# A change to a kernel

A Trainium2 kernel in raw Bass for eight cores. Each change is traced through the code before it is run; then its result is given, and at the end why.

## The inputs

From the reference program:

~~~python
kernel_name = 'mk_decoder_preln_d1_seqx_r4_3db0e2'
~~~

The reference program's inputs, by name, type and shape, before any split over the cores:

~~~text
x: float32 [8, 512, 512]
ctx_2048: float32 [8, 64, 512]
itok_BxS_0_1023: int32 [8, 512]
L0_attn_wq: float32 [512, 512]
L0_attn_wk: float32 [512, 256]
L0_attn_wv: float32 [512, 256]
L0_attn_wo: float32 [512, 512]
L0_xattn_W_kvc: float32 [512, 128]
L0_xattn_W_dq: float32 [512, 192]
L0_xattn_W_uq: float32 [192, 2048]
L0_xattn_W_qr: float32 [192, 1024]
L0_xattn_W_uk: float32 [128, 2048]
L0_xattn_W_kr: float32 [128, 64]
L0_xattn_W_uv: float32 [128, 2048]
L0_xattn_W_o: float32 [2048, 512]
L0_ffn_w_gate: float32 [2048, 512]
L0_ffn_w_up: float32 [2048, 512]
L0_ffn_w_down: float32 [512, 2048]
~~~

## The kernel

This version passes the check below. Parts that the changes do not touch are left out, as marked.

~~~python
from contextlib import ExitStack
import concourse.bass as bass
from concourse import mybir
P = 128
F32 = mybir.dt.float32
F32R = mybir.dt.float32r
BF16 = mybir.dt.bfloat16
F8 = mybir.dt.float8e4
I32 = mybir.dt.int32
ALU = mybir.AluOpType
ACT = mybir.ActivationFunctionType
AX = mybir.AxisListType
NCORES = 8
S, D = 512, 512
NT, KC = S // P, D // P
H, G, HD = 16, 8, 32
HP = H // 2
LK, KVC, QC, R = 64, 128, 192, 64
QH = QC // 2
# ... lines 20 to 23 left out
MAGIC = 12582912.0
SELF_SCALE = float(HD) ** -0.5
X_SCALE = float(P + R) ** -0.5
C512 = float(D) ** -0.5
# ... lines 28 to 43 stand in the diff
HIDDEN_BANK = [[4, 5, 6, 7], [4, 5, 6, 7], [4, 5, 6, 7], [2, 3, 4, 5]]
DOWN_T_BANK = [[2, 3], [2, 3], [0, 6], [0, 6]]
# ... lines 46 to 52 stand in the diff
smax_ps smax nms nmt_ps nmt st_ps probs low_sum high_sum pv den at wo_ps x1
dq_ps qc qc_lo wqr_hi wqr_lo ak_hi ak_lo vp_hi vp_lo xr_ps xcs sc_ps masked centred xexp xden xprob pt_ps ptx ptx_lo xo_ps x2 maskt ks_ones
had_ps fsc gdiag fround fint fintT_ps fintT gate_ps up_ps sg silu hid
xt_lo low_half high_half hid_sum hid_diff had2_ps f2sc f2round f2int
f2int_tail f2intT_ps f2intT f2intT_tail down_ps y dve_step pool_step
""".split()
def block_kernel(nc, x, seg, ctxT, wq, wk, wv, wo, wkvc, wdq, wuqT, wqr, wuk, wkr2, wkrs2, wuv, wox,
                 gateT, upT, downT, had, rope_self, rope_cross, krope, iota, ident, out):
    ctx = ExitStack()
    with ctx:
# ... lines 63 to 69 left out
        def place(name, shape, dt, offset=None):
            size = {F32: 4, F32R: 4, I32: 4, BF16: 2, F8: 1}[dt]
            for n in shape[1:]:
                size *= n
            return nc.alloc_sbuf_tensor_at(name, shape, dt, offset=room(size) if offset is None else offset)
        A_W = room(16384)
        wq_sb = place("wq_sb", [P, KC, D], F32, A_W)
        wk_sb = place("wk_sb", [P, KC, G * HD], F32, A_W + 8192)
# ... lines 78 to 81 left out
        A_ROT = room(16384)
        rot = place("rot", [P, 4, S], F32, A_ROT)
        parts = place("parts", [P, 4, S], F32R, A_ROT + 8192)
        had_sb = place("had_sb", [P, KC, D], F32R, A_ROT)
# ... lines 86 to 105 left out
        negsplit = place("negsplit", [P, 2, NT, H], F32R)
        xmax = place("xmax", [P, NT, H], F32)
        xsum = place("xsum", [P, NT, H], F32)
        xrec = place("xrec", [P, NT, H], F32)
# ... lines 110 to 116 left out
        kvT = place("kvT", [P, LK], F32)
        A_Q, A_K, A_V, A_P, A_XT, A_XN = (room(n) for n in (32768, 16384, 4096, 16384, 8192, 4096))
        A_VP = room(16384)
        A_AK = room(8192)
        ak0 = place("ak0", [QH, H * LK], F32, A_AK)
        ak1 = place("ak1", [QH, H * LK], F32, A_AK + 4096)
        kd = place("kd", [P, 2, P], F32)
        A_ST = room(32768)
        wst = place("wst", [P, KC * F], F32, A_ST)
        gate_w = place("gate_w", [P, KC, F], F8)
        A_UP = room(8192)
        up_w = place("up_w", [P, KC, F], F8, A_UP)
        qs = place("qs", [P, H, S], F32R, A_Q)
        ks = place("ks", [P, G, S], F32R, A_K)
# ... lines 131 to 136 stand in the diff
        xq_lo = place("xq_lo", [P, KC, S], F32R, A_AK)
        wq_hi = place("wq_hi", [P, KC, D], F32R, A_ST + 16384)
        wq_lo = place("wq_lo", [P, KC, D], F32R, A_ST + 24576)
        aT = place("aT", [P, KC, S], F32, A_XT)
        xn = place("xn", [P, 2, D], F32, A_XN)
        rows = place("rows", [H, S], F32R, A_XN)
        rcp = place("rcp", [P, S], F32, A_XN + 2048)
        vp = place("vp", [P, HP, D], F32, A_VP)
        ctxT_sb = place("ctxT_sb", [P, KC, LK], F32, A_VP)
        wkvc_sb = place("wkvc_sb", [P, KC, KVC], F32, A_VP + 1024)
        wkr_sb = place("wkr_sb", [P, 2, P], F32, A_VP + 3072)
        krope_sb = place("krope_sb", [P, 4, LK], F32, A_VP + 4096)
# ... lines 149 to 157 stand in the diff
        ex = place("ex", [P, 2, H, LK], F32, A_Q + 16384)
        ptx = [place(f"ptx{n}", [P, HP, P], F32R, (A_Q + 24576, A_W + 12288)[n]) for n in range(2)]
        ptx_lo = [place(f"ptx_lo{n}", [P, HP, P], F32R, A_XT + 4096 * n) for n in range(2)]
        qc = [place(f"qc{m}", [QH, S], F32R, A_Q + 28672 + 2048 * m) for m in range(2)]
        qc_lo = [place(f"qc_lo{m}", [QH, S], F32R, A_V + 2048 * m) for m in range(2)]
        wqr_hi = [place(f"wqr_hi{m}", [QH, H * R], F32R, A_K + 4096 * m) for m in range(2)]
        wqr_lo = [place(f"wqr_lo{m}", [QH, H * R], F32R, A_W + 8192 + 4096 * m) for m in range(2)]
        ak_hi = [place(f"ak_hi{m}", [QH, H * LK], F32R, A_W + 4096 * m) for m in range(2)]
        ak_lo = [place(f"ak_lo{m}", [QH, H * LK], F32R, A_AK + 4096 * m) for m in range(2)]
        vp_hi = place("vp_hi", [P, HP, D], F32R, A_P)
        vp_lo = place("vp_lo", [P, HP, D], F32R, A_VP)
        ropex_sb = place("ropex_sb", [P, 2, S], F32, A_K + 8192)
        xT3 = place("xT3", [P, KC, P], F32R, A_K + 12288)
        fv = place("fv", [P, D], F32, A_K + 14336)
        xT3_lo = place("xT3_lo", [P, KC, P], F32R, A_V)
        fq = place("fq", [P, D], BF16, A_V + 2048)
# ... lines 174 to 176 left out
        sg = place("sg", [P, 2, 512], F32, A_Q + 8192)
        sgate = place("sgate", [P, 2, 512], F32, A_Q + 12288)
        hid = [place(f"hid{n}", [P, FC, P], F32, (A_P, A_K, A_ST)[n]) for n in range(3)]
        hid_b = [place(f"hid_b{n}", [P, FC, P], F32, (A_P + 8192, A_Q + 16384)[n]) for n in range(2)]
        fv2 = place("fv2", [P, F], F32, A_Q)
        f2q = place("f2q", [P, 2, F], BF16, A_VP)
        f2qT = place("f2qT", [P, FC, P], BF16, A_Q + 28672)
        ps = ctx.enter_context(nc.psum_tensor("ps", [P, 8, 512], F32))
        sems = {n: ctx.enter_context(nc.semaphore(n)) for n in SEMAPHORES}
# ... lines 186 to 198 left out
        def _(sp):
            def load(name, *pairs):
                for dst, src in pairs:
                    sp.dma_start(dst, src).then_inc(sems[name], 16)
            def load_ffn(n, quarters=range(4)):
                w = (gateT, upT, downT)[n].rearrange("(c p) n -> p c n", p=P)
                to = wst[:, :].rearrange("p (c n) -> p c n", n=w.shape[2])
                for quarter in quarters:
                    if n:
                        sp.wait_ge(sems["ternary"], 4 * n + quarter - 3)
# ... lines 209 to 218 stand in the diff
                    for c in range(3):
                        if kinds[c] != kind:
                            continue
# ... lines 222 to 228 stand in the diff
            load("in_wk", (wk_sb[:, :, :], wk.rearrange("(c p) n -> p c n", p=P)))
            load("in_wq", (wq_sb[:, :, :], wq.rearrange("(c p) n -> p c n", p=P)))
            load("in_rope", (rope_sb[:, :, :], rope_self))
            load("in_ctx", (ctxT_sb[:, :, :], ctxT.rearrange("(c p) n -> p c n", p=P)),
                 (wkvc_sb[:, :, :], wkvc.rearrange("(c p) n -> p c n", p=P)),
                 (wkr_sb[:, 0, :], wkr2), (wkr_sb[:, 1, :], wkrs2), (krope_sb[:, :, :], krope))
            load("in_wv", (wv_sb[:, :, :], wv.rearrange("(c p) n -> p c n", p=P)))
            load("in_seg", (seg_i[:, :], seg))
# ... lines 237 to 265 stand in the diff
            load("in_wqr", (wqr0[:, :], wqr[0:QH, :]), (wqr1[:, :], wqr[QH:QC, :]))
            sp.wait_ge(sems["st_ps"], 2 * H)
            load("in_rope_x", (ropex_sb[:, :, :], rope_cross))
            load_ffn(2)
            for t in range(NT):
                sp.wait_ge(sems["y"], t + 1)
                sp.dma_start(out[t * P:(t + 1) * P, :], xcur[:, t, :]).then_inc(sems["store"], 16)
            sp.wait_ge(sems["store"], 16 * NT)
        @block.tensor
        def _(pe):
# ... lines 276 to 291 left out
            def warm_up(count, b):
                take(b)
                for _ in range(count):
                    pe.matmul(ps[:, b, 0:P], ones[:, :], ones[:, :], start=True, stop=True)
            def project_keys(odd, half):
# ... lines 297 to 323 left out
            def rotary_keys():
                pe.wait_ge(sems["kv"], 1)
                for v in range(2):
                    mm = pe.matmul(ps[:, 1, v * LK:(v + 1) * LK], wkr_sb[:, v, :], kvT[:, :], start=True, stop=True)
                mm.then_inc(sems["kr_ps"], 1)
                reader[1] = ("kr", 1)
            def by_heads(w, name, half, b, heads=range(8)):
                if 0 in heads:
                    pe.wait_ge(sems["in_wuk" if name == "kT" else "in_wuv"], 16)
                    take(b)
                for u in heads:
                    mm = pe.matmul(ps[:, b, u * LK:(u + 1) * LK], w[:, 8 * half + u, :], kvT[:, :], start=True, stop=True)
                if 7 in heads:
                    mm.then_inc(sems[name + "_ps"], 1)
                    reader[b] = (name, half + 1)
            def keys_of_latent_queries(half, m, heads):
                lo, hi = ((0, QH), (QH, QC))[m]
                if heads == 0:
                    pe.wait_ge(sems["in_wuqT"], 16)
                    pe.wait_ge(sems["kT"], half + 1)
                    take(m)
                for u in range(4 * heads, 4 * heads + 4):
                    h = 8 * half + u
                    mm = pe.matmul(ps[0:hi - lo, m, u * LK:(u + 1) * LK], wuqT_sb[:, h, lo:hi], kT[:, h, :],
                                   start=True, stop=True)
                if heads:
                    mm.then_inc(sems["ak_ps"], 1)
                    reader[m] = ("ak", 2 * half + m + 1)
# ... lines 352 to 361 stand in the diff
            def sum_weights(n):
                pe.wait_ge(sems["wabs"], 4 * n + 4)
                b = TOTAL_BANK[n]
                take(b)
                pe.matmul(ps[:, b, 0:4], ones[:, :], wabs[:, n, :], start=True, stop=True).then_inc(sems["wtot_ps"], 1)
                reader[b] = ("wtot", n + 1)
            def values(t, chunks=range(KC)):
# ... lines 369 to 372 left out
                for c in chunks:
                    mm = pe.matmul(ps[:, b, 0:G * HD], xT[:, c, t * P:(t + 1) * P], wv_sb[:, c, :],
# ... lines 375 to 378 left out
            def scores_for_max(n):
                h, t, b0 = MAX_JOBS[n]
                take(b0, b0 + 1)
                for u in range(2):
                    mm = pe.matmul(ps[:, b0 + u, :], qs[0:96, h + u, t * P:(t + 1) * P], ks[0:96, h // 2, :],
# ... lines 384 to 386 left out
            def maxima_to_rows(hg):
                pe.wait_ge(sems["nms"], hg + 1)
# ... lines 389 to 413 left out
            def denominators(c, part=0, parts=1):
                b = WEIGHED[c] + 1
                if part == 0:
                    take(b)
                    pe.wait_ge(sems["low_sum"], 2 * c + (2 if parts == 1 else 1))
                    pe.wait_ge(sems["high_sum"], 2 * c + (2 if parts == 1 else 1))
# ... lines 420 to 468 left out
            def cross_scores(t):
# ... lines 470 to 472 left out
                for hb in range(2):
# ... lines 474 to 478 left out
                    for u in range(4):
                        p = 4 * hb + u
                        pe.wait_ge(sems["xcs"], HP * (t // 2) + p + 1)
# ... lines 482 to 496 left out
            def cross_out(t, pairs=range(HP)):
                b = 2 + t % 2
                if 0 in pairs:
# ... lines 500 to 502 left out
                    pe.wait_ge(sems["vp_lo"], HP)
# ... lines 504 to 564 left out
            def ffn_down(t):
                if t == 0:
                    pe.wait_ge(sems["ternary"], 12)
# ... lines 568 to 576 left out
            warm_up(12, 7)
            pe.wait_ge(sems["in_ident"], 16)
            for t in range(NT):
                transposes_of_xn(t, t % 2)
                if t < 2:
                    warm_up(2, 7)
# ... lines 583 to 585 left out
            for odd in range(2):
                project_keys(odd, 1)
            latent_context()
            project(1)
            rotary_keys()
            project(2)
            for half in range(2):
# ... lines 593 to 618 stand in the diff
            scores(0)
            scores(1)
            for j in range(0, 2 * H, 2):
                if j + 2 == H:
                    pe.wait_ge(sems["rows_in"], 64)
                if j + 2 < 2 * H:
                    scores(j + 2)
                    scores(j + 3)
                if j == MAXIMA_AT:
                    maxima_to_rows(1)
# ... lines 629 to 634 stand in the diff
                    denominators(KC - 1, (j - 2 * H + 6) // 2, 3)
            pe.wait_ge(sems["in_wo"], 16)
            pe.wait_ge(sems["at"], KC - 1)
            for t in range(2):
# ... lines 639 to 646 left out
            pe.wait_ge(sems["in_wdq"], 16)
# ... lines 648 to 650 left out
            pe.wait_ge(sems["in_wqr"], 32)
            rope_queries(0)
            latent_queries(1)
            sum_weights(1)
# ... lines 655 to 669 left out
            pe.wait_ge(sems["in_had"], 16)
# ... lines 671 to 677 left out
            pe.wait_ge(sems["ternary"], 8)
# ... lines 679 to 695 left out
        def _(act):
            def copy_out(name, k, to, b, cols=512):
                act.wait_ge(sems[name + "_ps"], k)
                act.copy(to, ps[0:to.shape[0], b, 0:cols]).then_inc(sems[name], 1)
            def evacuate_xt(n, b, to):
                act.wait_ge(sems["xt_ps"], n + 1)
# ... lines 702 to 711 stand in the diff
                w = ternary_w[n][:, :, :].rearrange("p c n -> p (c n)")[:, cols]
                act.activation(w, wst[:, cols], ACT.Sign, saturate=False).then_inc(sems["signs"], 1)
            def sums(n, quarter):
                act.wait_ge(sems["signs"], 4 * n + quarter + 1)
                cols = slice(F * quarter, F * (quarter + 1))
                act.activation(wst[:, cols], wst[:, cols], ACT.Abs, accum_out=wabs[:, n, quarter:quarter + 1]
                               ).then_inc(sems["wabs"], 1)
            def signs_and_sums(n, quarter):
                signs(n, quarter)
                sums(n, quarter)
            def values(t):
                act.wait_ge(sems["v_ps"], t + 1)
                act.copy(vw[:, t, :], ps[:, t % 2, 0:G * HD]).then_inc(sems["vw"], 1)
            def maxima(hg):
                act.wait_ge(sems["nmt_ps"], hg + 1)
                if hg:
                    act.wait_ge(sems["rows_in"], 32)
                act.copy(rows[:, :], ps[0:H, 0, :]).then_inc(sems["nmt"], 1)
# ... lines 730 to 791 left out
            def ffn_int2T(t):
                for half in range(2) if t < 2 else (0,):
# ... lines 794 to 796 left out
                    act.copy(f2qT[:, 8 * half:8 * half + 8, :].rearrange("p c q -> p (c q)"),
                             ps[:, DOWN_T_BANK[t][half], :].bitcast(BF16)).then_inc(sems["f2intT"], 1)
            act.wait_ge(sems["in_ident"], 16)
            act.copy(ident_b[:, :], ident_f[:, :]).then_inc(sems["ident_b"], 1)
            for t in range(NT):
                q = slice(t * P, (t + 1) * P)
                evacuate_xt(t, t % 2, xT[:, :, q])
                act.wait_ge(sems["xt"], t + 1)
                act.copy(xq_hi[:, :, q], xT[:, :, q]).then_inc(sems["xq_hi"], 1)
            act.wait_ge(sems["in_wq"], 16)
            for half in range(2):
                cols = slice(256 * half, 256 * half + 256)
                act.copy(wq_hi[:, :, cols], wq_sb[:, :, cols]).then_inc(sems["wq_hi"], 1)
            copy_out("kv", 1, kvT[:, :], 7, LK)
            high_parts(0)
# ... lines 812 to 846 stand in the diff
            for m in range(2):
                act.copy(wqr_hi[m][:, :], (wqr0, wqr1)[m][:, :]).then_inc(sems["wqr_hi"], 1)
            signs_and_sums(1, 2)
            for half in range(2):
                for t in (2 * half, 2 * half + 1):
                    evacuate_xt(4 + t, 4 + t % 2, xT[:, :, t * P:(t + 1) * P])
                if half:
                    act.wait_ge(sems["wo_ps"], NT)
                    for m in range(2):
                        act.copy(ak_hi[m][:, :], (ak0, ak1)[m][:, :]).then_inc(sems["ak_hi"], 1)
                    signs_and_sums(1, 3)
                for m in range(2):
                    act.wait_ge(sems["dq_ps"], 2 * half + m + 1)
                    act.copy(qc[m][:, 256 * half:256 * half + 256], ps[0:QH, 6 + m, 0:256]).then_inc(sems["qc"], 1)
            for p in range(HP):
                act.copy(vp_hi[:, p, :], vp[:, p, :]).then_inc(sems["vp_hi"], 1)
            act.wait_ge(sems["den"], KC)
            signs_and_sums(2, 0)
            cross_exp(0)
            signs_and_sums(2, 1)
            cross_exp(1)
            signs_and_sums(2, 2)
# ... lines 869 to 898 left out
        def _(dve):
# ... lines 900 to 915 left out
            def context_keys():
# ... lines 917 to 924 left out
                for v in range(2):
                    for u in range(2):
                        q = slice(64 * u, 64 * u + 64)
                        dve.tensor_tensor(kd[q, v, q], ktmp[q, 2 * v, :], ktmp[q, 2 * v + 1, :], ALU.add
                                          ).then_inc(sems["kd"], 1)
            def thresholds(n):
                dve.wait_ge(sems["wtot_ps"], n + 1)
                dve.tensor_reduce(wsum[:, n:n + 1], ps[:, TOTAL_BANK[n], 0:4], AX.X, ALU.add).then_inc(sems["wtot"], 1)
                dve.wait_ge(sems["wtot"], n + 1)
                step(dve.tensor_scalar(wsc[:, n:n + 1], wsum[:, n:n + 1], 1.0 / (F * D), EPS, ALU.mult, ALU.max))
                settle()
                step(dve.tensor_scalar(wthr[:, n:n + 1], wsc[:, n:n + 1], 0.5, None, ALU.mult))
                settle()
            def ternary(n, quarter):
                cols = slice(F * quarter, F * (quarter + 1))
                w = ternary_w[n][:, :, :].rearrange("p c n -> p (c n)")[:, cols]
                dve.scalar_tensor_tensor(w, wst[:, cols], wthr[:, n:n + 1], w, ALU.is_gt, ALU.mult, saturate=False
                                         ).then_inc(sems["ternary"], 1)
            def rotate(j):
                if j:
                    dve.wait_ge(sems["rope_l"], 2 * j)
                for v in (0, 2, 1, 3):
                    dve.wait_ge(sems["proj"], 2 * j + v % 2 + 1)
                    dve.tensor_tensor(rot[:, v, :], ps[:, 2 + 2 * j + v % 2, :], rope_sb[:, (v + v // 2) % 2, :],
                                      ALU.mult).then_inc(sems["rope_m"], 1)
            def combine(j):
                dve.wait_ge(sems["rope_m"], 4 * j + 4)
# ... lines 952 to 958 stand in the diff
                                      ALU.subtract).then_inc(sems["rope_l"], 1)
            def maximum(n):
                h, t, b0 = MAX_JOBS[n]
# ... lines 962 to 964 left out
            def split_maxima(hg):
                dve.wait_ge(sems["smax"], 16 * (hg + 1))
                m = negmax[:, :, 8 * hg:8 * hg + 8]
                step(dve.tensor_copy(negsplit[:, hg, :, 0:8], m))
                settle()
                dve.tensor_tensor(negsplit[:, hg, :, 8:16], m, negsplit[:, hg, :, 0:8].bitcast(F32), ALU.subtract
                                  ).then_inc(sems["nms"], 1)
            def sum_probabilities(n):
                first, second = (pt[(4 * n + m) % 6][:, :] for m in (1, 3))
                total = psum[:, 1, :]
                if n % 2:
                    dve.wait_ge(sems["probs"], 4 * n + 2)
                    dve.wait_ge(sems["high_sum"], n)
                    step(dve.tensor_tensor(total, total, first, ALU.add))
                    dve.wait_ge(sems["probs"], 4 * n + 4)
                    settle()
                    dve.tensor_tensor(total, total, second, ALU.add).then_inc(sems["high_sum"], 1)
                    return
                dve.wait_ge(sems["probs"], 4 * n + 4)
# ... lines 984 to 990 stand in the diff
                dve.wait_ge(sems["den"], c + 1)
                if c:
                    dve.wait_ge(sems["at"], c)
# ... lines 994 to 997 left out
            def rotate_queries(half):
                if half:
                    dve.wait_ge(sems["sc_ps"], 2)
                else:
                    dve.wait_ge(sems["in_rope_x"], 16)
                for p in range(HP):
                    m = HP * half + p
                    dve.wait_ge(sems["xr_ps"], m + 1)
                    q = slice(256 * half, 256 * half + 256)
# ... lines 1007 to 1009 left out
            def latent_low(half):
                for m in range(2):
                    dve.wait_ge(sems["qc"], 2 * half + m + 1)
                    q = slice(256 * half, 256 * half + 256)
                    dve.tensor_tensor(qc_lo[m][:, q], ps[0:QH, 6 + m, 0:256], qc[m][:, q].bitcast(F32),
                                      ALU.subtract).then_inc(sems["qc_lo"], 1)
            def cross_low(t):
                for hb in range(2):
# ... lines 1018 to 1021 left out
                    dve.tensor_tensor(ptx_lo[t % 2][:, 4 * hb:4 * hb + 4, :].rearrange("p c q -> p (c q)"), ps[:, hb, :],
                                      hi, ALU.subtract).then_inc(sems["ptx_lo"], 1)
            def mask_and_centre(t):
# ... lines 1025 to 1031 left out
                dve.tensor_tensor(e, ps[:, b0:b0 + 2, :].rearrange("p b (h k) -> p (b h) k", k=LK),
                                  maskt[:, t:t + 1, :].broadcast_to([P, H, LK]), ALU.add).then_inc(sems["masked"], 1)
# ... lines 1034 to 1043 left out
            def residual2(t):
                dve.wait_ge(sems["xo_ps"], t + 1)
                dve.tensor_tensor(xcur[:, t, :], ps[:, 2 + t % 2, :], xcur[:, t, :], ALU.add).then_inc(sems["x2"], 1)
# ... lines 1047 to 1087 left out
            def high_level(t, level):
# ... lines 1089 to 1092 left out
                src, dst = (hid[t % 3], hid_b[t % 2]) if level % 2 == 0 else (hid_b[t % 2], hid[t % 3])
# ... lines 1094 to 1134 left out
            def ffn_out(t):
                dve.wait_ge(sems["down_ps"], t + 1)
                dve.scalar_tensor_tensor(xcur[:, t, :], ps[:, DOWN_BANK[t], :], f2s[:, t, 5:6], xcur[:, t, :],
                                         ALU.mult, ALU.add).then_inc(sems["y"], 1)
# ... lines 1139 to 1144 left out
            for half in range(2):
                q = slice(256 * half, 256 * half + 256)
                dve.wait_ge(sems["xq_hi"], 2 * half + 2)
                dve.tensor_tensor(xq_lo[:, :, q], xT[:, :, q], xq_hi[:, :, q].bitcast(F32), ALU.subtract
                                  ).then_inc(sems["xq_lo"], 1)
            dve.wait_ge(sems["wq_hi"], 1)
            dve.tensor_tensor(wq_lo[:, :, 0:256], wq_sb[:, :, 0:256], wq_hi[:, :, 0:256].bitcast(F32), ALU.subtract
# ... lines 1152 to 1154 left out
            combine(0)
            low_parts(0)
            rotate(1)
            combine(1)
# ... lines 1159 to 1178 stand in the diff
                dve.wait_ge(sems["x1"], t + 1)
                ln_stats(4 + t, xcur[:, t, :])
# ... lines 1181 to 1186 stand in the diff
            thresholds(1)
            for quarter in range(2):
                ternary(1, quarter)
            mask_and_centre(0)
            ternary(1, 2)
# ... lines 1192 to 1195 left out
            ternary(1, 3)
# ... lines 1197 to 1267 left out
        def _(pool):
# ... lines 1269 to 1285 left out
            pool.tensor_tensor(wq_lo[:, :, 256:512], wq_sb[:, :, 256:512], wq_hi[:, :, 256:512].bitcast(F32), ALU.subtract
                               ).then_inc(sems["wq_lo2"], 1)
            pool.wait_ge(sems["in_seg"], 16)
            pool.wait_ge(sems["in_iota"], 16)
            step(pool.tensor_copy(seg_f[:, :], seg_i[:, :]))
            settle()
            step(pool.tensor_scalar(seg_8[:, :], seg_f[:, :], -8.0, None, ALU.add))
            settle()
            for t in range(NT):
# ... lines 1295 to 1297 left out
                last = pool.tensor_tensor(maskt[:, t, :], maskt[:, t, :], mask_lo[:, :], ALU.add)
                if t < NT - 1:
                    step(last)
                    settle()
            last.then_inc(sems["maskt"], 1)
# ... lines 1303 to 1317 stand in the diff
                if n % 2:
                    pool.wait_ge(sems["probs"], 4 * n + 1)
                    pool.wait_ge(sems["low_sum"], n)
                    step(pool.tensor_tensor(total, total, first, ALU.add))
                    pool.wait_ge(sems["probs"], 4 * n + 3)
                    settle()
                    pool.tensor_tensor(total, total, second, ALU.add).then_inc(sems["low_sum"], 1)
                    return
                pool.wait_ge(sems["probs"], 4 * n + 3)
# ... lines 1327 to 1336 stand in the diff
            for m in range(2):
                low_parts(m, wqr_lo[m][:, :], (wqr0, wqr1)[m][:, :], wqr_hi[m][:, :], "wqr")
            for t in range(NT):
                rsqrt(4 + t)
            for m in range(2):
                low_parts(m, ak_lo[m][:, :], (ak0, ak1)[m][:, :], ak_hi[m][:, :], "ak")
            for p in range(HP):
                low_parts(p, vp_lo[:, p, :], vp[:, p, :], vp_hi[:, p, :], "vp")
            def normalise(t):
                pool.wait_ge(sems["xden"], t + 1)
                e = ex[:, t % 2, :, :]
                pool.tensor_tensor(e, e, xrec[:, t, :].unsqueeze(2).broadcast_to([P, H, LK]), ALU.mult
# ... lines 1349 to 1354 left out
            def low_half(t):
                pool.wait_ge(sems["hid"], FG * t + 2)
                for level in range(3):
                    if level:
                        settle()
                    src, dst = (hid[t % 3], hid_b[t % 2]) if level % 2 == 0 else (hid_b[t % 2], hid[t % 3])
                    a, b = (w[:, 0:FC // 2, :].rearrange("p (r u m) q -> p r u (m q)", u=2, m=1 << level)
                            for w in (src, dst))
                    step(pool.tensor_tensor(b[:, :, 0, :], a[:, :, 0, :], a[:, :, 1, :], ALU.add))
                    last = pool.tensor_tensor(b[:, :, 1, :], a[:, :, 0, :], a[:, :, 1, :], ALU.subtract)
# ... lines 1365 to 1368 left out
            def hidden_differences(t):
# ... lines 1370 to 1372 left out
                pool.tensor_tensor(hid[t % 3][:, FC // 2:FC, :], a[:, 0:FC // 2, :], a[:, FC // 2:FC, :], ALU.subtract
# ... lines 1374 to 1377 left out
def _tables(np):
    f = np.float32
    had = np.array([[1.0]], f)
    while had.shape[0] < D:
# ... lines 1382 to 1388 stand in the diff
    c, s = np.cos(ang2[:, :LK]), np.sin(ang2[:, :LK])
    krope = np.stack([np.concatenate([c, c]), np.concatenate([-s, s]), np.concatenate([s, s]),
                      np.concatenate([c, -c])])
    krope = np.tile(krope, (1, 2, 1)).transpose(1, 0, 2).astype(f)
    iota = np.tile(np.arange(LK, dtype=f), (P, 1))
    return dict(had=had, rope_self=rope_self, rope_cross=rope_cross, krope=krope, iota=iota, ident=np.eye(P, dtype=f))
def kernel(x, ctx_2048, itok_BxS_0_1023, L0_attn_wq, L0_attn_wk, L0_attn_wv, L0_attn_wo, L0_xattn_W_kvc,
           L0_xattn_W_dq, L0_xattn_W_uq, L0_xattn_W_qr, L0_xattn_W_uk, L0_xattn_W_kr, L0_xattn_W_uv,
           L0_xattn_W_o, L0_ffn_w_gate, L0_ffn_w_up, L0_ffn_w_down):
    import numpy as np
    import concourse.bacc as bacc
    from concourse.bass_utils import run_bass_kernel_spmd as run
    a = np.asarray
# ... lines 1402 to 1409 stand in the diff
        wuv=a(L0_xattn_W_uv), wox=a(L0_xattn_W_o),
        gateT=a(L0_ffn_w_gate).T, upT=a(L0_ffn_w_up).T, downT=a(L0_ffn_w_down).T,
        **_tables(np),
    )
    shared = {name: np.ascontiguousarray(v) for name, v in shared.items()}
    rows, context, segments = a(x), a(ctx_2048), a(itok_BxS_0_1023)
    maps = [dict(shared, x=np.ascontiguousarray(rows[c]), ctxT=np.ascontiguousarray(context[c].T),
                 seg=np.ascontiguousarray(segments[c].reshape(NT, P).T)) for c in range(NCORES)]
    nc = bacc.Bacc("TRN2", target_bir_lowering=False, num_devices=NCORES)
    args = {name: nc.dram_tensor(f"in_{name}", v.shape, mybir.dt.from_np(v.dtype), kind="ExternalInput").ap()
            for name, v in maps[0].items()}
    out = nc.dram_tensor("out_0", (S, D), F32, kind="ExternalOutput").ap()
    block_kernel(nc, out=out, **args)
    r = run(nc, [{f"in_{name}": v for name, v in m.items()} for m in maps], core_ids=list(range(NCORES)))
    return np.stack([r.results[c]["out_0"] for c in range(NCORES)])
~~~

## The check

Each version is built for the chip and then run in the instruction-level simulator with its race detector on. The run must end, and the outputs must be finite and agree with the reference within bounds. A version can fail by a data race, a semaphore race, a deadlock, NaN or inf, wrong values, a read of memory that it has not written, or a refusal by the build. The simulator fills memory that was never written with NaN and refuses most reads of bytes that still belong to an earlier tile.

## Change 1, to the kernel above

~~~diff
--- before.py
+++ after.py
@@ -28,16 +28,18 @@
 C2048 = float(F) ** -0.5
 STACKED = 6 * 16
 MAX_JOBS = [(8 * (n // 16) + 2 * (n % 4), n % 16 // 4, 2 + 2 * (n % 3)) for n in range(32)]
-BESIDE = [("latent", 0, 0, 0), ("latent", 0, 0, 1), ("latent", 0, 1, 0), ("latent", 0, 1, 1), ("latent", 1, 0, 0),
-          ("latent", 1, 0, 1), ("latent", 1, 1, 0), ("latent", 1, 1, 1), ("heads", 0, 0), ("heads", 0, 1),
-          ("heads", 1, 0), ("heads", 1, 1), ("none",), ("none",), ("outputs", 0), ("outputs", 1), ("values", 2, 0),
-          ("values", 2, 1), ("none",), ("outputs", 2), ("outputs", 3), ("values", 3, 0), ("values", 3, 1), ("none",),
-          ("outputs", 4), ("outputs", 5), ("none",), ("outputs", 6), ("outputs", 7), ("none",), ("none",), ("none",)]
-SIGNS_BESIDE = [3, 11, 15, 22]
-SUMS_BESIDE = [8, 12, 17, 25]
+BESIDE = [("keys", 1, 0, 0), ("keys", 1, 0, 1), ("keys", 1, 1, 0), ("keys", 1, 1, 1),
+          ("values", 2, 0), ("values", 2, 1), ("values", 3, 0), ("values", 3, 1),
+          ("vT", 0, 0), ("vT", 0, 1), ("vT", 1, 0), ("vT", 1, 1),
+          ("warm", 0), ("warm", 0), ("warm", 0), ("warm", 0), ("warm", 0), ("warm", 1), ("warm", 1), ("warm", 1),
+          ("outputs", 0), ("none",), ("warm", 1), ("outputs", 1), ("warm", 0), ("warm", 0),
+          ("outputs", 2), ("warm", 1), ("warm", 1), ("outputs", 3), ("warm", 0), ("warm", 0)]
+OUTPUTS_AT = [2, 6, 10, 14]
+SIGNS_AT = [3, 8, 12]
+SUMS_AT = [7, 11, 15]
 MAXIMA_AT = 2
 WEIGHED = [6, 0, 6, 0]
-TOTAL_BANK = [0, 0, 5]
+TOTAL_BANK = [7, 0, 5]
 FRONT_BANK = [7, 6, 0, 7]
 GATE_BANK = [1, 3, 1, 3]
 UP_BANK = [[2, 4, 5, 6], [2, 4, 5, 6], [2, 0, 6, 2], [2, 0, 6, 7]]
@@ -46,7 +48,8 @@
 DOWN_BANK = [1, 0, 1, 7]
 SEMAPHORES = """
 x_in0 x_in1 x_in2 x_in3 in_ident in_ctx in_wk in_wq in_wv in_rope in_wuk in_wuqT in_wuv in_wox0 in_wox1 in_wox2 in_wox3
-in_iota in_seg in_wo in_wdq in_wqr in_rope_x in_had in_ffn0 in_ffn1 in_ffn2 in_ffn3 stack0 stack1 stack2 rows_in store
+in_wox4 in_wox5 in_wox6 in_wox7
+in_iota in_seg in_wo in_wdq in_wqr in_rope_x in_had in_ffn0 in_ffn1 in_ffn2 in_ffn3 stack0a stack0b stack1a stack1b stack2 rows_in store
 const_ones xq_hi xq_lo wq_hi wq_lo wq_lo2 kd_zero ident_b mv rstd xn xt_ps xt proj v_ps vw rope_m rope_c rope_h rope_l
 kv_ps kv kr_ps kr kd kT_ps kT vT_ps vT ak_ps ak vo_ps vo
 signs wabs wtot_ps wtot ternary
@@ -131,6 +134,8 @@
         vw = place("vw", [P, NT, G * HD], F32, A_V)
         pt = [place(f"pt{n}", [P, 1024], F32, A_P + 4096 * n if n < 4 else A_W + 8192 + 4096 * (n - 4)) for n in range(6)]
         parts1 = place("parts1", [P, 4, S], F32R, A_VP + 7168)
+        parts2 = place("parts2", [P, 4, S], F32R, A_ST + 16384)
+        parts_of = (parts, parts1, parts2)
         psum = place("psum", [P, 2, 1024], F32, A_ROT + 8192)
         xT = place("xT", [P, KC, S], F32, A_XT)
         xq_hi = place("xq_hi", [P, KC, S], F32R, A_UP)
@@ -149,9 +154,10 @@
         ktmp = place("ktmp", [P, 4, LK], F32, A_VP + 5120)
         wuk_sb = place("wuk_sb", [P, H, P], F32, A_P)
         wuv_sb = place("wuv_sb", [P, H, P], F32, A_P + 8192)
-        wox_sb = [place(f"wox_sb{n}", [P, 2, D], F32, A_P + 4096 * n) for n in range(4)]
-        wuqT_sb = place("wuqT_sb", [P, H, QC], F32, A_Q + 16384)
-        kT = place("kT", [P, H, LK], F32, A_Q + 28672)
+        wox_sb = [place(f"wox_sb{n}", [P, 2, D], F32, (A_P, A_P + 8192, A_UP, A_ROT)[n // 2] + 4096 * (n % 2))
+                  for n in range(HP)]
+        wuqT_sb = place("wuqT_sb", [P, H, QC], F32, A_ST)
+        kT = place("kT", [P, H, LK], F32, A_ST + 12288)
         vT = place("vT", [P, H, LK], F32)
         xc = place("xc", [P, HP, 256], F32, A_Q)
         xs = place("xs", [P, HP, 256], F32, A_Q + 8192)
@@ -209,10 +215,11 @@
                     c = slice(w.shape[1] // 4 * quarter, w.shape[1] // 4 * (quarter + 1))
                     load(f"in_ffn{quarter}", (to[:, c, :], w[:, c, :]))
             def load_wox(p):
-                load(f"in_wox{p % 4}", (wox_sb[p % 4][:, :, :],
-                                        wox[2 * P * p:2 * P * (p + 1), :].rearrange("(u p) n -> p u n", p=P)))
-            def stack(j):
-                dst = ks[:, :, :] if j == 0 else qs[:, G * (j - 1):G * j, :]
+                load(f"in_wox{p}", (wox_sb[p][:, :, :],
+                                    wox[2 * P * p:2 * P * (p + 1), :].rearrange("(u p) n -> p u n", p=P)))
+            def stack(j, half, done):
+                dst = ks[:, 4 * half:4 * half + 4, :] if j == 0 else qs[:, G * (j - 1) + 4 * half:G * (j - 1) + 4 * half + 4, :]
+                src = slice(64 * half, 64 * half + 64)
                 kinds = (0, 0, 1) if j == 0 else (0, 1, 0)
                 for kind in range(2):
                     sp.wait_ge(sems["rope_l" if kind else "rope_h"], 2 * j + 2)
@@ -222,7 +229,12 @@
                         for odd in range(2):
                             r0 = 32 * c + 16 * odd
                             sp.dma_start(dst[r0:r0 + 16, :, :].bitcast(F32),
-                                         (parts1 if j == 1 else parts)[:, 2 * kind + odd, :].bitcast(F32)).then_inc(sems[f"stack{j}"], 16)
+                                         parts_of[j][src, 2 * kind + odd, :].bitcast(F32)).then_inc(sems[done], 16)
+            def rows_of_maxima(hg):
+                sp.wait_ge(sems["nmt"], hg + 1)
+                for part in range(2):
+                    sp.dma_start(qs[96 + part:97 + part, 8 * hg:8 * hg + 8, :].bitcast(F32),
+                                 rows[8 * part:8 * part + 8, :].bitcast(F32)).then_inc(sems["rows_in"], 16)
             load("in_ident", (ident_f[:, :], ident))
             for t in range(NT):
                 load(f"x_in{t}", (xcur[:, t, :], x[t * P:(t + 1) * P, :]))
@@ -237,29 +249,33 @@
             load("in_iota", (iota_sb[:, :], iota))
             load("in_wuk", (wuk_sb[:, :, :].rearrange("p h n -> p (h n)"), wuk))
             load("in_wuqT", (wuqT_sb[:, :, :], wuqT.rearrange("(h p) n -> p h n", p=P)))
+            stack(0, 0, "stack0a")
+            stack(1, 0, "stack1a")
+            stack(1, 1, "stack1b")
             load("in_wuv", (wuv_sb[:, :, :].rearrange("p h n -> p (h n)"), wuv))
-            stack(0)
-            stack(1)
+            stack(0, 1, "stack0b")
+            stack(2, 0, "stack2")
+            stack(2, 1, "stack2")
+            sp.wait_ge(sems["kT_ps"], 2)
+            load_wox(0)
+            load_wox(1)
+            sp.wait_ge(sems["vT_ps"], 2)
+            load_wox(2)
+            load_wox(3)
+            sp.wait_ge(sems["ak_ps"], 4)
             load_ffn(0, (0,))
-            sp.wait_ge(sems["kT_ps"], 2)
-            for p in range(2):
-                load_wox(p)
-            load_ffn(0, (1, 2, 3))
-            sp.wait_ge(sems["ak_ps"], 4)
-            stack(2)
-            sp.wait_ge(sems["vT_ps"], 2)
-            for p in range(2, 4):
-                load_wox(p)
+            rows_of_maxima(0)
+            load_wox(4)
+            load_wox(5)
+            load_ffn(0, (1,))
+            sp.wait_ge(sems["stack2"], 2 * STACKED)
+            load_ffn(0, (2,))
+            load_wox(6)
+            load_wox(7)
+            load_ffn(0, (3,))
             load("in_wo", (wo_sb[:, :, :], wo.rearrange("(c p) n -> p c n", p=P)))
             load("in_wdq", (wdq_sb[:, :, :], wdq.rearrange("(c p) n -> p c n", p=P)))
-            for p in range(4, HP):
-                sp.wait_ge(sems["vo_ps"], p - 3)
-                load_wox(p)
-            for hg in range(2):
-                sp.wait_ge(sems["nmt"], hg + 1)
-                for part in range(2):
-                    sp.dma_start(qs[96 + part:97 + part, 8 * hg:8 * hg + 8, :].bitcast(F32),
-                                 rows[8 * part:8 * part + 8, :].bitcast(F32)).then_inc(sems["rows_in"], 16)
+            rows_of_maxima(1)
             load_ffn(1)
             sp.wait_ge(sems["pv"], 4 * KC)
             sp.wait_ge(sems["den"], KC)
@@ -352,10 +368,10 @@
             def values_to_outputs(p, b):
                 if p == 0:
                     pe.wait_ge(sems["vT"], 2)
-                pe.wait_ge(sems[f"in_wox{p % 4}"], 16 * (p // 4 + 1))
+                pe.wait_ge(sems[f"in_wox{p}"], 16)
                 take(b)
                 for u in range(2):
-                    mm = pe.matmul(ps[64 * u:64 * u + 64, b, :], vT[:, 2 * p + u, :], wox_sb[p % 4][:, u, :],
+                    mm = pe.matmul(ps[64 * u:64 * u + 64, b, :], vT[:, 2 * p + u, :], wox_sb[p][:, u, :],
                                    start=True, stop=True, tile_position=(0, 64 * u))
                 mm.then_inc(sems["vo_ps"], 1)
                 reader[b] = ("vo", p + 1)
@@ -593,26 +609,31 @@
                 by_heads(wuk_sb, "kT", half, half)
             values(0)
             values(1)
-            pe.wait_ge(sems["stack0"], STACKED)
-            pe.wait_ge(sems["stack1"], STACKED)
+            for m in range(2):
+                for heads in range(2):
+                    keys_of_latent_queries(0, m, heads)
+            pe.wait_ge(sems["stack0a"], STACKED)
+            pe.wait_ge(sems["stack1a"], STACKED)
             for n in range(32):
+                if n == 2:
+                    pe.wait_ge(sems["stack1b"], STACKED)
                 if n == 16:
-                    pe.wait_ge(sems["stack2"], STACKED)
+                    pe.wait_ge(sems["stack0b"], STACKED)
+                    pe.wait_ge(sems["stack2"], 2 * STACKED)
                 scores_for_max(n)
                 work, *which = BESIDE[n]
-                if work == "values":
+                if work == "keys":
+                    keys_of_latent_queries(*which)
+                elif work == "values":
                     values(which[0], range(2 * which[1], 2 * which[1] + 2))
-                elif work == "heads":
+                elif work == "vT":
                     by_heads(wuv_sb, "vT", which[0], which[0], range(4 * which[1], 4 * which[1] + 4))
-                elif work == "latent":
-                    keys_of_latent_queries(*which)
                 elif work == "outputs":
                     values_to_outputs(which[0], which[0] % 2)
-                elif n >= 28:
-                    warm_up(2, 1)
+                elif work == "warm":
+                    warm_up(1, which[0])
                 if n == 21:
                     maxima_to_rows(0)
-            sum_weights(0)
             pe.wait_ge(sems["rows_in"], 32)
             pe.wait_ge(sems["ks_ones"], 1)
             pe.wait_ge(sems["vw"], 4)
@@ -629,6 +650,10 @@
                 weigh(j // 8, j % 8 // 2)
                 if j and j % 8 == 0:
                     denominators(j // 8 - 1)
+                if j in OUTPUTS_AT:
+                    values_to_outputs(4 + OUTPUTS_AT.index(j), 1)
+                if j == 16:
+                    sum_weights(0)
                 if j >= 2 * H - 4:
                     if j == 2 * H - 4:
                         denominators(KC - 1, 0, 3)
@@ -702,10 +727,8 @@
                 act.copy(to, ps[:, b, :].rearrange("p (c q) -> p c q", c=KC)).then_inc(sems["xt"], 1)
             def high_parts(j):
                 act.wait_ge(sems["rope_c"], 2 * j + 2)
-                if j == 2:
-                    act.wait_ge(sems["stack0"], STACKED)
                 for odd in range(2):
-                    act.copy((parts1 if j == 1 else parts)[:, odd, :], rot[:, 2 * odd, :]).then_inc(sems["rope_h"], 1)
+                    act.copy(parts_of[j][:, odd, :], rot[:, 2 * odd, :]).then_inc(sems["rope_h"], 1)
             def signs(n, quarter):
                 act.wait_ge(sems[f"in_ffn{quarter}"], 16 * (n + 1))
                 cols = slice(F * quarter, F * (quarter + 1))
@@ -812,35 +835,42 @@
             high_parts(1)
             for half in range(2):
                 copy_out("kT", half + 1, kT[:, 8 * half:8 * half + 8, :].rearrange("p h k -> p (h k)"), half)
+            high_parts(2)
             values(0)
-            high_parts(2)
             values(1)
+            for m in range(2):
+                copy_out("ak", m + 1, (ak0, ak1)[m][:, 0:512], m)
             for n in range(32):
                 work, *which = BESIDE[n]
-                if work == "values" and which[1] == 1:
+                if work == "keys" and which[2] == 1:
+                    m = which[1]
+                    copy_out("ak", 2 + m + 1, (ak0, ak1)[m][:, 512:1024], m)
+                elif work == "values" and which[1] == 1:
                     values(which[0])
-                elif work == "latent" and which[2] == 1:
-                    half, m = which[0:2]
-                    copy_out("ak", 2 * half + m + 1, (ak0, ak1)[m][:, 512 * half:512 * half + 512], m)
+                elif work == "vT" and which[1] == 1:
+                    half = which[0]
+                    copy_out("vT", half + 1, vT[:, 8 * half:8 * half + 8, :].rearrange("p h k -> p (h k)"), half)
                 elif work == "outputs":
                     p = which[0]
                     if p == 0:
                         act.wait_ge(sems["kd"], 4)
-                        act.wait_ge(sems["stack1"], STACKED)
+                        act.wait_ge(sems["stack1a"], STACKED)
+                        act.wait_ge(sems["stack1b"], STACKED)
                     copy_out("vo", p + 1, vp[:, p, :], p % 2)
-                elif work == "heads" and which[1] == 1:
-                    half = which[0]
-                    copy_out("vT", half + 1, vT[:, 8 * half:8 * half + 8, :].rearrange("p h k -> p (h k)"), half)
                 if n == 21:
                     maxima(0)
-                elif n in SIGNS_BESIDE:
-                    signs(0, SIGNS_BESIDE.index(n))
-                elif n in SUMS_BESIDE:
-                    sums(0, SUMS_BESIDE.index(n))
+            signs_and_sums(0, 0)
             for j in range(2 * H):
                 exponentials(j)
                 if j == MAXIMA_AT + 3:
                     maxima(1)
+                if j - 3 in OUTPUTS_AT:
+                    p = 4 + OUTPUTS_AT.index(j - 3)
+                    copy_out("vo", p + 1, vp[:, p, :], 1)
+                elif j in SIGNS_AT:
+                    signs(0, 1 + SIGNS_AT.index(j))
+                elif j in SUMS_AT:
+                    sums(0, 1 + SUMS_AT.index(j))
             signs_and_sums(1, 0)
             signs_and_sums(1, 1)
             act.wait_ge(sems["in_wqr"], 32)
@@ -952,7 +982,7 @@
                 dve.tensor_tensor(rot[:, 0, :], rot[:, 0, :], rot[:, 1, :], ALU.subtract).then_inc(sems["rope_c"], 1)
                 dve.tensor_tensor(rot[:, 2, :], rot[:, 2, :], rot[:, 3, :], ALU.add).then_inc(sems["rope_c"], 1)
             def low_parts(j):
-                to = parts1 if j == 1 else parts
+                to = parts_of[j]
                 for odd in range(2):
                     dve.wait_ge(sems["rope_h"], 2 * j + odd + 1)
                     dve.tensor_tensor(to[:, 2 + odd, :], rot[:, 2 * odd, :], to[:, odd, :].bitcast(F32),
@@ -984,7 +1014,7 @@
                 if n:
                     dve.wait_ge(sems["den"], n // 2)
                 else:
-                    dve.wait_ge(sems["stack2"], STACKED)
+                    dve.wait_ge(sems["stack0b"], STACKED)
                 dve.tensor_tensor(total, first, second, ALU.add).then_inc(sems["high_sum"], 1)
             def normalise_heads(c):
                 dve.wait_ge(sems["pv"], 4 * c + 4)
@@ -1159,20 +1189,22 @@
             low_parts(1)
             context_keys()
             rotate(2)
+            combine(2)
+            low_parts(2)
             for n in range(32):
                 maximum(n)
                 if n % 16 == 15:
                     split_maxima(n // 16)
-            thresholds(0)
-            ternary(0, 0)
-            ternary(0, 1)
             for n in range(2 * KC - 1):
-                sum_probabilities(n)
-                if n in (0, 3):
-                    ternary(0, 2 + n // 3)
                 if n and n % 2 == 0:
                     normalise_heads(n // 2 - 1)
+                if n == 4:
+                    thresholds(0)
+                sum_probabilities(n)
+                if n in (4, 6):
+                    ternary(0, n // 2 - 2)
             normalise_heads(KC - 1)
+            ternary(0, 2)
             for t in range(NT):
                 dve.wait_ge(sems["wo_ps"], t + 1)
                 dve.tensor_tensor(xcur[:, t, :], ps[:, t + 2, :], xcur[:, t, :], ALU.add).then_inc(sems["x1"], 1)
@@ -1181,6 +1213,7 @@
                 if t:
                     ln_normalise(4 + t - 1, xcur[:, t - 1, :])
             ln_normalise(7, xcur[:, 3, :])
+            ternary(0, 3)
             latent_low(0)
             rotate_queries(0)
             latent_low(1)
@@ -1303,15 +1336,6 @@
             pool.wait_ge(sems["maskt"], 1)
             pool.memset(ks[96:98, :, :].bitcast(F32), 1.0).then_inc(sems["ks_ones"], 1)
             pool.wait_ge(sems["ks_ones"], 1)
-            pool.wait_ge(sems["rope_m"], 12)
-            pool.tensor_tensor(rot[:, 0, :], rot[:, 0, :], rot[:, 1, :], ALU.subtract).then_inc(sems["rope_c"], 1)
-            pool.tensor_tensor(rot[:, 2, :], rot[:, 2, :], rot[:, 3, :], ALU.add).then_inc(sems["rope_c"], 1)
-            for odd in range(2):
-                pool.wait_ge(sems["rope_h"], 5 + odd)
-                pool.tensor_tensor(parts[:, 2 + odd, :], rot[:, 2 * odd, :], parts[:, odd, :].bitcast(F32),
-                                   ALU.subtract).then_inc(sems["rope_l"], 1)
-            pool.wait_ge(sems["stack2"], STACKED)
-            pool.dma_start(had_sb[:, :, :], had.rearrange("(c p) n -> p c n", p=P)).then_inc(sems["in_had"], 16)
             def sum_probabilities(n):
                 first, second = (pt[(4 * n + m) % 6][:, :] for m in (0, 2))
                 total = psum[:, 0, :]
@@ -1327,10 +1351,13 @@
                 if n:
                     pool.wait_ge(sems["den"], n // 2)
                 else:
-                    pool.wait_ge(sems["stack2"], STACKED)
+                    pool.wait_ge(sems["stack0b"], STACKED)
                 pool.tensor_tensor(total, first, second, ALU.add).then_inc(sems["low_sum"], 1)
             for n in range(2 * KC - 1):
                 sum_probabilities(n)
+                if n == 4:
+                    pool.wait_ge(sems["vo_ps"], HP)
+                    pool.dma_start(had_sb[:, :, :], had.rearrange("(c p) n -> p c n", p=P)).then_inc(sems["in_had"], 16)
             def low_parts(n, to, whole, hi, name):
                 pool.wait_ge(sems[name + "_hi"], n + 1)
                 pool.tensor_tensor(to, whole, hi.bitcast(F32), ALU.subtract).then_inc(sems[name + "_lo"], 1)
@@ -1382,7 +1409,7 @@
         had = np.block([[had, had], [had, -had]]).astype(f)
     inv = (f(1.0) / np.power(f(10000.0), np.arange(0, HD, 2, dtype=f) / f(HD))).astype(f)
     ang = (np.arange(S, dtype=f)[:, None] * inv[None, :]).T.astype(f)
-    rope_self = np.stack([np.cos(ang), np.sin(ang)], axis=1).repeat(8, axis=0).astype(f)
+    rope_self = np.tile(np.stack([np.cos(ang), np.sin(ang)], axis=1).repeat(4, axis=0), (2, 1, 1)).astype(f)
     inv2 = (f(1.0) / np.power(f(10000.0), np.arange(R // 2, dtype=f) / f(R // 2))).astype(f)
     ang2 = (np.arange(S, dtype=f)[:, None] * inv2[None, :]).T.astype(f)
     rope_cross = np.tile(np.stack([np.cos(ang2), np.sin(ang2)], axis=1), (4, 1, 1)).astype(f)
@@ -1402,8 +1429,8 @@
     wkr = a(L0_xattn_W_kr)
     swapped = np.concatenate([wkr[:, R // 2:], wkr[:, :R // 2]], axis=1)
     shared = dict(
-        wq=a(L0_attn_wq).reshape(D, 2, 8, HD // 2, 2).transpose(0, 1, 4, 3, 2).reshape(D, D),
-        wk=a(L0_attn_wk).reshape(D, G, HD // 2, 2).transpose(0, 3, 2, 1).reshape(D, G * HD),
+        wq=a(L0_attn_wq).reshape(D, 2, 2, 4, HD // 2, 2).transpose(0, 1, 5, 2, 4, 3).reshape(D, D),
+        wk=a(L0_attn_wk).reshape(D, 2, 4, HD // 2, 2).transpose(0, 4, 1, 3, 2).reshape(D, G * HD),
         wv=a(L0_attn_wv), wo=a(L0_attn_wo), wkvc=a(L0_xattn_W_kvc), wdq=a(L0_xattn_W_dq),
         wuqT=a(L0_xattn_W_uq).T, wqr=a(L0_xattn_W_qr), wuk=a(L0_xattn_W_uk),
         wkr2=np.concatenate([wkr, wkr], axis=1), wkrs2=np.concatenate([swapped, swapped], axis=1),
~~~

### Trace

1. Hunks in order:
- Constants: BESIDE, OUTPUTS_AT, SIGNS_AT and SUMS_AT are rewritten; TOTAL_BANK[0] goes from 0 to 7.
- Semaphores: in_wox4..7, stack0a/0b and stack1a/1b are added.
- Tiles: parts2 at A_ST+16384; wox_sb in eight slots over A_P, A_UP and A_ROT; wuqT_sb at A_ST; kT at A_ST+12288.
- SP: `stack` is halved, with a new order for wox, ffn, maxima rows and stacks.
- PE: new waits, half-0 latent keys ahead of the maxima, outputs 4..7 on bank 1, and `sum_weights(0)` at j == 16.
- ACT: high_parts(2) is earlier, with the ak, vo, signs and sums placements moved.
- DVE: combine(2) and low_parts(2) are added; thresholds(0) and ternary(0, q) are later, with ternary(0, 3) after `ln_normalise(7)`.
- Pool: the rotary block is gone and the had load is moved into the sum loop.
- Host: rope_self, wq and wk layouts.

2. Layout. wk columns become odd*128 + half*64 + i*4 + g. rope_self is repeated 4 times and tiled twice, so partition p holds i = (p % 64)//4. `stack` reads 64 partitions into 16 rows by 4 heads, so source partition 64*half + 4*i + g lands in row i, head g. The wq transpose (0,1,5,2,4,3) gives the same order. These agree.

3. Do the stack waits cover the reads? A half issues 3 values of `c` × 2 odds = 6 DMAs, 96 = STACKED. stack2 receives both halves, and the wait is 2 * STACKED. Job 0 has h = 0 and ks 0 (halves 0a, 1a). Job 2 has h = 4, guarded by `if n == 2` on stack1b. Job 16 has h = 8 and ks 4, guarded by stack0b and stack2. Each read is covered.

4. A_ST. wuqT is 16*192*4 = 12288 bytes and kT 4096, so they end at 16384; parts2 takes 16384..24576 over wq_hi. high_parts(2) follows rope_c 6, hence rope_m 12, hence proj 6, so wq_hi has been read. Ffn quarters are 8192 bytes: quarters 0 and 1 follow `ak_ps` 4, and quarters 2 and 3 follow stack2 at 192. Nothing is overwritten early.

5. wox slots. Slots 0 and 1 follow kT_ps 2; slots 2 and 3 follow vT_ps 2. Slots 4 and 5 cover xq_hi, whose projections precede ak_ps 4 on PE, and the skill page on TensorE has matmuls complete in order. Slots 6 and 7 cover rot and follow stack2, hence rope_l 6. The had load over slots 6 and 7 waits for `vo_ps` at HP. The exponentials' pt in A_P comes after ACT has seen vo_ps 4. psum over parts waits for stack0b, and vp over parts1 waits for both stack1 halves.

6. Removed Pool block. combine(2) on DVE waits for rope_m 12. low_parts(2) waits for rope_h 5 and 6, from ACT's high_parts(2), which waits for rope_c 6. ACT's earlier kT copies need only PE work before the maxima. No cycle.

7. Does bank 1 in the second phase block? At j = 16, denominators(1) takes bank 1, whose last reader is vo 8. ACT makes that copy at j = 17, after exponentials(17). PE issued scores(17) at j = 14, so ACT reaches the copy. `sum_weights(0)` needs wabs 4, whose last sum is at ACT j = 15. thresholds(0) follows on DVE after normalise_heads(1), which needs den 2 from PE's j = 16. The ACT tests do not clash: output copies are at 5, 9, 13, 17; signs at 3, 8, 12; sums at 7, 11, 15. This part moves.

8. The later ternary. `load_ffn(1)` runs `sp.wait_ge(sems["ternary"], 4 * n + quarter - 3)`: values 1, 2, 3, 4 for quarters 0..3. DVE now supplies 1 at n = 4, 2 at n = 6, 3 after normalise_heads(KC - 1), and 4 only after `ln_normalise(7, ...)`. In the old order ternary(0, 3) ran at n = 3 of the sum loop. Question: does anything before the new ternary(0, 3) depend on what SP issues after load_ffn(1)?

9. SP side. After load_ffn(1) come the pv and den waits and only then `load("in_wqr", ...)`. SP works through its stream in order, so with quarter 3 waiting for ternary 4, in_wqr stays at 0.

10. ACT side. After its 2*H loop ACT runs signs_and_sums(1, 0) and (1, 1), which need ternary 1 and 2; both arrive. Next is `act.wait_ge(sems["in_wqr"], 32)`, and only then the two `wqr_hi` copies. wqr_hi stays at 0.

11. Pool side. After `sum_probabilities` for all n come `low_parts(m, wqr_lo[m]...)`, with `pool.wait_ge(sems[name + "_hi"], n + 1)`, which is wqr_hi 1. The loop `rsqrt(4 + t)` stands after it in program order. The layer norm's inverse deviations 4..7 are therefore never made.

12. DVE side. wo_ps 1..4 arrive, since in_wo was loaded before load_ffn(1), and ln_stats(4) runs. At t = 1 comes `ln_normalise(4, ...)`. The bodies of ln_normalise and rsqrt are left out; the semaphore list has mv and rstd, and the printed order places rsqrt on Pool between statistics and normalisation. Normalisation must use that result, so DVE stops before reaching ternary(0, 3). No printed line elsewhere calls rsqrt(4..7) or increments `ternary` a fourth time.

13. The cycle: DVE ternary(0, 3) ← ln_normalise ← Pool rsqrt(4) ← wqr_hi ← ACT's in_wqr wait ← SP behind load_ffn(1) quarter 3 ← ternary 4 ← DVE. No timing breaks it, because each edge is program order or a count with one source. In the old order ternary 4 came before the layer norm, so that edge did not exist.

14. Forecast: layouts, banks and overlays traced above close, and no earlier fault was found. The four-engine cycle is met on every schedule, subject only to the unprinted rstd wait inside ln_normalise. The run is expected to stop for ever after the first attention block.

Verdict before the run: it deadlocks (chance of passing: 6 in 100).

### Result

The version deadlocked.

~~~text
DeadlockException: Deadlock detected!
simulate(): machine quiescent with 29 timeline(s) still parked — deadlock:
  core 0 I-2584: parked on SemWait { wait: SyncWait { sync_type: semaphore, id: 125, ant_name: Some("in_wqr"), wait_mode: sem_ge_imm, wait_value: Some(32), wait_reg: None }, receive_overhead_ns: 8 }
  core 0 I-275: parked on SemWait { wait: SyncWait { sync_type: semaphore, id: 176, ant_name: Some("ternary"), wait_mode: sem_ge_imm, wait_value: Some(4), wait_reg: None }, receive_overhead_ns: 0 }
  core 0 I-3043: parked on SemWait { wait: SyncWait { sync_type: semaphore, id: 148, ant_name: Some("rstd"), wait_mode: sem_ge_imm, wait_value: Some(5), wait_reg: None }, receive_overhead_ns: 11 }
[cut]
~~~

## Trying a fix

Steps 8 to 13 found this fault: in_wqr waits for 32 on ACT, ternary for 4 on SP and rstd for 5 on DVE. The late ternary(0, 3) set it off. The fourth count must precede the first ln_normalise; directly after ternary(0, 2), it needs nothing from Pool.

~~~diff
--- before.py
+++ after.py
@@ -1206,4 +1206,5 @@
             normalise_heads(KC - 1)
             ternary(0, 2)
+            ternary(0, 3)
             for t in range(NT):
                 dve.wait_ge(sems["wo_ps"], t + 1)
@@ -1214,5 +1215,4 @@
                     ln_normalise(4 + t - 1, xcur[:, t - 1, :])
             ln_normalise(7, xcur[:, 3, :])
-            ternary(0, 3)
             latent_low(0)
             rotate_queries(0)
~~~

thresholds(0) has waited for a total that needs all four wabs counts, so the signs and absolute values of quarter 3 are ready. SP gets ternary 4, reaches in_wqr, and ACT and Pool go on to rstd. The count stays four and no tile moves. The risk is a race or wrong value in code that the deadlock hid, chiefly reuse of A_UP, A_ROT or A_W; the traced overlays are ordered. Chance of passing: 87 in 100.

The patched version passed the check.

The run confirms that the cycle is gone and that no race or wrong value lay behind it; the patched version was not run on a chip. The patch cures the fault. It gives up the deferral of `ternary(0, 3)` behind the layer norm, so that work now stands before the first `x1` addition on DVE. "must precede the first ln_normalise" is too strong: by the printed waits SP could instead issue `in_wqr`, with the `pv` and `den` waits that stand before it, ahead of quarter 3 of `load_ffn(1)`. The lines that place `wqr0` and `wqr1` are left out. "it needs nothing from Pool" is also too broad: `normalise_heads(KC - 1)` before it waits for `den`, and `denominators` on PE waits for Pool's `low_sum`. It needs nothing that Pool does after its sum loop.

## Why change 1 failed

The rule is from the code: each engine obeys its own waits in order, and a count with one source cannot arrive while that source waits, through other engines, for work queued behind the wait. Before the change, `ternary(0, 2 + n // 3)` at n = 3 of the sum loop gave the count ahead of the layer norm, and so protected the same SP order. The waits are real semaphores, so a chip would hang too; the Trainium skill's page on debugging hangs names unsatisfiable semaphore waits as a cause.

The trace in hindsight. The forecast was right, by the true cause. Steps 8 to 13 decided it, the step 9 observation about SP's order above all. Step 12 rested on the left-out bodies of `ln_normalise` and `rsqrt`; the parked wait on `rstd` bears out that reading, and so does the pass of the patched version, which moves only `ternary(0, 3)`. The layouts, overlays and bank order closed in steps 2 to 7 are consistent with that pass, though some rest on left-out lines such as the exponentials' waits.

To carry over. When an increment is moved later on one engine, list every queue that waits for that count, and check whether anything issued behind such a wait feeds, through other engines, the work now placed before the increment.
